# A change to a kernel

A Trainium2 kernel in Tile for eight cores. Each change is traced through the code before it is run; then its result is given, and at the end why.

## The inputs

From the reference program:

~~~python
kernel_name = 'mk_adj_ffn_d1_adj_r2_55d0ba'
~~~

The reference program's inputs, by name, type and shape, before any split over the cores:

~~~text
x: bfloat16 [4096, 256]
adj: bfloat16 [4096, 4096]
L0_gnn_W: bfloat16 [256, 256]
L0_gnn_b: bfloat16 [256]
L0_ffn_W_fc1: bfloat16 [512, 256]
L0_ffn_b_fc1: bfloat16 [512]
L0_ffn_W_in: bfloat16 [2048, 512]
L0_ffn_conv_w: bfloat16 [1024, 4]
L0_ffn_conv_b: bfloat16 [1024]
L0_ffn_W_xproj: bfloat16 [64, 1024]
L0_ffn_W_dt: bfloat16 [1024, 32]
L0_ffn_b_dt: bfloat16 [1024]
L0_ffn_A_log: bfloat16 [1024, 16]
L0_ffn_D: bfloat16 [1024]
L0_ffn_W_out: bfloat16 [512, 1024]
L0_ffn_W_fc2: bfloat16 [256, 512]
L0_ffn_b_fc2: bfloat16 [256]
~~~

## The kernel

This version passes the check below. Parts that the changes do not touch are left out, as marked.

~~~python
from concourse import mybir, bass
F32 = mybir.dt.float32
BF = mybir.dt.bfloat16
ALU = mybir.AluOpType
AF = mybir.ActivationFunctionType
ET = mybir.EngineType
AX = ("core_a", "core_b", "hbm")
RG = [list(range(8))]
NG = 4
SPLIT = (0, 3)
H = 512
def input_shard_spec():
# ... lines 13 to 21 left out
class Buf:
    def __init__(self, tag):
        self.tag, self.users, self.held = tag, [], False
# ... lines 25 to 27 left out
        self.opts, self.fn, self.deps, self.pos = opts, fn, deps, pos
        self.acq, self.rel, self.dma, self.lat, self.grp = acq, rel, dma, lat, grp
        self.start = self.end = self.done = None
        self.eng = None
class Sched:
# ... lines 33 to 35 left out
    def add(self, eng, cost, fn, deps=(), pos=0.0, acq=(), rel=(), dma=0, lat=0, grp=None, coll=False, behind=None):
        opts = eng if isinstance(eng, dict) else {eng: cost}
        n = Node(isinstance(eng, dict), opts, fn, [d for d in deps if d is not None], pos, list(acq), list(rel), dma, lat, grp)
        n.coll, n.behind = coll, behind
# ... lines 40 to 43 left out
    def run(self):
# ... lines 45 to 57 left out
        while pend:
# ... lines 59 to 73 left out
            for n in ready:
# ... lines 75 to 96 left out
                if n.dma:
                    s = max(n.end + n.lat, dmafree)
                    dmafree = s + n.dma / 333
                    n.done = dmafree + 400 + self.HOP + (n.dma / 333 if n.coll else 0)
                else:
                    n.done = n.end + n.lat + self.HOP
# ... lines 103 to 110 left out
                order.append(n)
# ... lines 112 to 115 left out
            if pend:
                if not events:
                    raise RuntimeError("no schedule: %s %s %s %s" % (used, lock, [(b.tag, [(u.fn.__code__.co_firstlineno, u.pos, u.done) for u in b.users]) for b in relq if b.tag == "m"], [(m.pos, m.fn.__code__.co_firstlineno, m.opts, [b.tag for b in m.acq]) for m in pend[:8]]))
# ... lines 119 to 121 left out
    def fits(self, n, used):
        need = {}
        for b in n.acq:
            need[b.tag] = need.get(b.tag, 0) + 1
        return not any(used[k] + v > self.caps[k] for k, v in need.items())
def kernel(tc, ins, outs):
    nc = tc.nc
    out = outs[0]
    x, adj = ins["x"], ins["adj"]
    Wg, bg = ins["L0_gnn_W"], ins["L0_gnn_b"]
    Wfc1, bfc1 = ins["L0_ffn_W_fc1"], ins["L0_ffn_b_fc1"]
    Win = ins["L0_ffn_W_in"]
    cw, cb_ = ins["L0_ffn_conv_w"], ins["L0_ffn_conv_b"]
    Wx, Wdt, bdt = ins["L0_ffn_W_xproj"], ins["L0_ffn_W_dt"], ins["L0_ffn_b_dt"]
# ... lines 136 to 144 stand in the diff
            tc.tile_pool(name="dr", bufs=1, space=bass.MemoryType.DRAM) as dr:
        def mt(shape, dt=F32, name="m"):
            return ps.tile(shape, dt, name=name, tag="m", bufs=CAP["m"])
        def wt(tag, shape, dt=BF, name=None):
            return sb.tile(shape, dt, name=name or tag, tag=tag, bufs=CAP[tag])
        def ct(name, shape, dt=F32):
            return sb.tile(shape, dt, name=name)
        idn = ct("idn", [128, 128], BF)
        nc.gpsimd.memset(idn[:], 0.0)
        nc.gpsimd.affine_select(out=idn[:], in_=idn[:], compare_op=ALU.not_equal, fill=1.0,
                                base=0, pattern=[[-1, 128]], channel_multiplier=1)
        ones = ct("ones", [128, 1], BF)
        nc.vector.memset(ones[:], 1.0)
        onesr = ct("onesr", [1, H], BF)
# ... lines 159 to 161 left out
        c40 = ct("c40", [128, 1])
        nc.vector.memset(c40[:], 40.0)
# ... lines 164 to 167 left out
        adjT = ct("adjT", [128, NG, 32, 128], BF)
        xs = ct("xs", [128, 32, 256], BF)
        xo = ct("xo", [128, NG, 256], BF)
        xso = ct("xso", [128, NG, 256], BF)
# ... lines 172 to 174 left out
        WgT = ct("WgT", [128, 2, 256], BF)
        bgb = ct("bgb", [128, 256], BF)
        bf2r = ct("bf2r", [1, 256], BF)
        Wuz = ct("Wuz", [128, 2, 256], BF)
        buz = ct("buz", [128, 2])
        dgw = ct("dgw", [128, 4, 128], BF)
        dgD = ct("dgD", [128, 128], BF)
        cbt = ct("cbt", [128, 1])
        WxT = ct("WxT", [128, 64], BF)
        Wd = ct("Wd", [128, 128], BF)
        bdr = ct("bdr", [1, 128], BF)
        Aneg = ct("Aneg", [128, 16])
        Wo = ct("Wo", [128, 8, 256], BF)
        hl = ct("hl", [128, 16])
        mv = ct("mv", [128, NG, 2])
        lnv = ct("lnv", [128, NG])
        lrs = ct("lrs", [128, NG])
        lsum = ct("lsum", [128, NG])
        cwn = ct("cwn", [128, 4], BF)
        cbn = ct("cbn", [128, 1], BF)
        dpn = ct("dpn", [128, 1], BF)
        wxn = ct("wxn", [64, 128], BF)
        wdn = ct("wdn", [128, 32], BF)
        aln = ct("aln", [128, 16], BF)
        bf1 = ct("bf1", [128, 4], BF)
        cwf = ct("cwf", [128, 4])
# ... lines 201 to 206 stand in the diff
            def op():
                o = mk()
                st["o"] = o
                st["cm"] = tc.collective(replica_groups=RG, shared_outs=[o[part]], sems=1)
                st["cc"] = st["cm"].__enter__()
            def trig():
                cc, o = st["cc"], st["o"]
                (sem,) = cc.sems
                inc = cc.remote_dma_broadcast_einops(o[part], src()[part], remote_sem=sem, **kw)
                cc.wait_inc(sem, inc, acquire=[o[part]])
                st["cm"].__exit__(None, None, None)
                R[key] = o
                R["trig", key] = cc.last_trigger
            cb = Buf("c")
            a = add("G", 60, op, list(opn_deps), pos, acq=list(acq) + [cb], lat=1200)
            n = add("G", 60, trig, list(deps) + [a], pos, rel=list(rel) + [cb], dma=nbytes, lat=500, coll=True)
            N[key] = n
            N["open", key] = a
            return n
        def load(q, fn, nbytes, pos, deps=(), acq=(), k=1):
            return add(q, 460 * k, fn, deps, pos, acq=acq, dma=nbytes, lat=1300)
        def rows(t, g, q, pidv):
            v = t[1024 * g:1024 * (g + 1), q].rearrange("(p r) f -> r p f", r=8)
            return v[bass.ds(pidv, 1)].rearrange("o p f -> (o p) f")
        add("A", 1300, lambda: nc.scalar.preload_act_table_set("natural_log_exp_and_others"), pos=-100)
        ld_xo = [load("A", lambda g=g: nc.scalar.dma_start(out=xo[:, g, :], in_=rows(x, g, slice(0, 256), pida)),
                      65536, -99) for g in range(NG)]
        anb, ld_an = {}, {}
        for g in range(NG):
            for hh in range(2):
                b = anb[g, hh] = Buf("bc")
                def f(g=g, hh=hh):
                    t = R["an", g, hh] = wt("bc", [128, 2048], name="an")
                    nc.sync.dma_start(out=t[:], in_=rows(adj, g, slice(hh * 2048, hh * 2048 + 2048), pid))
                ld_an[g, hh] = load("S", f, 512 << 10, -98, acq=[b])
        ld_xs = []
        for g in range(NG):
            def f(g=g):
                nc.sync.dma_start(out=xs[:, 8 * g:8 * g + 8, :],
                                  in_=x[1024 * g:1024 * g + 1024, :].rearrange("(p r) f -> p r f", r=8))
            ld_xs.append(load("S", f, 512 << 10, -97))
        stn = []
        for g in range(NG):
            def f(g=g):
                st = sb.tile([128, 6], F32, name="st", tag="st", bufs=2)
                nc.vector.bn_stats(st[:], xo[:, g, :])
                nc.vector.bn_aggr(mv[:, g, :], st[:])
# ... lines 254 to 258 left out
        for g in range(NG):
            for q in range(4):
                mb = Buf("m")
                def f(g=g, q=q):
                    tp = R["tp", g, q] = mt([128, 8, 128], BF, name="tp")
                    v = R["an", g, q // 2][:, (q % 2) * 1024:(q % 2 + 1) * 1024]
                    v = v.rearrange("p (i r) -> p r i", r=8)
                    for k in range(8):
                        nc.tensor.transpose(tp[:, k, :], v[:, k], idn[:])
                tn = add("T", 560, f, [ld_an[g, q // 2]], -96 + g * .01, acq=[mb], rel=[anb[g, q // 2]])
                def f2(e, g=g, q=q):
                    cp(e, adjT[:, g, q * 8:(q + 1) * 8, :], R["tp", g, q][:])
                evac[g, q] = add({"V": 640, "A": 920}, 0, f2, [tn], -96 + g * .01, rel=[mb])
            for q in range(4):
                def f(g=g, q=q):
                    if g == 0 and q == 0:
                        R["rs"] = ps.tile([128, NG], F32, name="rs", tag="g", bufs=1)
                    for jb in range(q * 8, q * 8 + 8):
                        nc.tensor.matmul(R["rs"][:, g:g + 1], lhsT=adjT[:, g, jb, :], rhs=ones[:],
                                         start=(jb == 0), stop=(jb == 31))
                rsn.append(add("T", 230, f, [evac[g, q]] + rsn[-1:], -96.5 + g * .01, acq=[rsb] if not rsn else []))
        def cp(e, o, i):
            if e == "A":
                nc.scalar.copy(o, i)
            else:
                ENG[e].tensor_copy(o, i)
        n1 = add("A", 220, lambda: nc.scalar.activation(lrs[:], R["rs"][:], AF.Ln, bias=onef[:]), rsn[-1:], -95, rel=[rsb])
        n_ds = add("A", 220, lambda: nc.scalar.activation(dself[:], lrs[:], AF.Exp, scale=-0.5), [n1], -94)
        n2 = add("V", 80, lambda: nc.vector.tensor_tensor(lsum[:], lnv[:], lrs[:], ALU.add), [n1, lnv_n], -95)
        n3 = add("A", 220, lambda: nc.scalar.activation(sc[:, :, 0], lsum[:], AF.Exp, scale=-0.5), [n2], -95)
        n4 = add("V", 80, lambda: nc.vector.scalar_tensor_tensor(sc[:, :, 1], mv[:, :, 0], -1.0, sc[:, :, 0],
                                                                 ALU.mult, ALU.mult), [n3], -95)
        n_sc = coll("scall", lambda: scall, lambda: sc, [n4], [], -95, 32768, repeat="R p c k -> S p R c k")
        wpos = -90
        nb = {}
        def wload(key, shape, mk, nbytes, deps, tag="bc"):
            b = nb[key] = Buf(tag)
            def f():
                t = R[key] = wt(tag, shape, name="wld")
                for o, i in mk(t):
                    d = nc.sync.dma_start(out=o, in_=i)
                    if key == "wgn":
                        tc.add_manual_dep(d.ins, R["trig", "scall"].ins.name, mybir.DependencyInfo(
                            mybir.DependencyClass.Sync, mybir.DependencyReason.DATA), reason="weights behind the scales")
            return load("S", f, nbytes, wpos, deps, acq=[b])
        def cload(pairs, nbytes, deps):
            def f():
                for o, i in pairs:
                    nc.sync.dma_start(out=o, in_=i)
            return load("S", f, nbytes, wpos, deps, k=len(pairs))
        l_wg = wload("wgn", [128, 2, 256], lambda t: [(t[:], Wg[:, :].rearrange("(a p) f -> p a f", p=128))], 131072, [n_sc])
        l_bg = cload([(bgb[:], bg[None, :].to_broadcast([128, 256]))], 65536, [n_sc])
        l_wu = wload("wu_n", [128, 2, 512], lambda t: [(t[:, 0, :], Win[bass.ds(pid * 128, 128), :]),
                                                       (t[:, 1, :], Win[bass.ds(pid * 128 + 1024, 128), :])], 262144, [n_sc])
        l_f1 = wload("fc1n", [128, 4, 256], lambda t: [(t[:], Wfc1[:, :].rearrange("(a p) f -> p a f", p=128))], 262144, [n_sc])
        l_s1 = cload([(bf1[:], bfc1[:].rearrange("(a p) -> p a", p=128)), (cwn[:], cw[:, :]),
                      (cbn[:], cb_[:, None])], 4096, [n_sc])
        l_s2 = cload([(wxn[:], Wx[:, :]), (wdn[:], Wdt[:, :]), (aln[:], Alog[:, :]), (bdr[:], bdt[None, :]),
                      (dpn[:], Dp[:, None])], 32768, [n_sc])
        xsn = []
        for b in range(32):
            def f(e, b=b):
                s0, s1 = scall[:, b % 8, b // 8, 0:1], scall[:, b % 8, b // 8, 1:2]
                if e == "A":
                    nc.scalar.activation(xs[:, b, :], xs[:, b, :], AF.Identity, bias=s1, scale=s0)
                else:
                    ENG[e].tensor_scalar(xs[:, b, :], xs[:, b, :], s0, s1, ALU.mult, ALU.add)
# ... lines 326 to 335 stand in the diff
                for k in range(2):
# ... lines 337 to 363 stand in the diff
                nc.vector.tensor_scalar(dgw[:, k, :], idn[:], cwf[:, k:k + 1], None, ALU.mult)
            nc.vector.tensor_copy(cbt[:], cbn[:])
        n_cw = add("V", 800, f, [l_s1], -75)
        def f():
            nc.vector.tensor_copy(dpf[:], dpn[:])
            nc.vector.tensor_scalar(dgD[:], idn[:], dpf[:], None, ALU.mult)
        n_dp = add("V", 350, f, [l_s2], -74)
        def f():
            t3 = R["tw3"] = mt([128, 64], BF, name="tw3")
            nc.tensor.transpose(t3[:], wxn[:], idn[0:64, 0:64])
        n_wx = pe_ev(100, f, {"V": 150, "A": 300}, lambda e: cp(e, WxT[:], R["tw3"][:]), [l_s2], -74)
        def f():
            t4 = R["tw4"] = mt([32, 128], BF, name="tw4")
            nc.tensor.transpose(t4[:], wdn[:], idn[:])
        def f2(e):
            cp(e, Wd[0:32, :], R["tw4"][:])
            cp(e, Wd[64:96, :], R["tw4"][:])
# ... lines 381 to 387 stand in the diff
            wpos = 0.1
            l_f2 = wload("fc2n", [128, 2, 512], lambda t: [(t[:], Wfc2[:, :].rearrange("(a p) m -> p a m", p=128))],
                         262144, [gate])
            n_wo.append(cload([(bf2r[:], bfc2[None, :])], 512, [gate]))
            l_wo = [wload(("won", j), [128, 4, 512], lambda t, j=j: [(t[:], Wout[:, j * 512:(j + 1) * 512].rearrange(
                "(a p) c -> p a c", p=128))], 524288, [gate]) for j in range(2)]
            def f():
                tw = R["tw5"] = mt([128, 4, 2, 128], BF, name="tw5")
# ... lines 396 to 403 stand in the diff
                    for j in range(2):
# ... lines 405 to 414 stand in the diff
        for g in range(NG):
            for k in range(2 if g in SPLIT else 1):
                OG[len(CH)] = ("og", g, k if g + 1 == NG else 0)
                CH.append((g, 64 * k, 64 if g in SPLIT else 128))
        def prep(c, p0, gate=None):
            gr, pr, RW = CH[c]
            T = 8 * RW
            nh_ = T // H
            sl = slice(pr, pr + RW)
            gb = Buf("g")
            prev = gate
            for q in range(4):
                for k in range(2):
                    def f(k=k, q=q):
                        if k == 0 and q == 0:
                            R["gs", c] = ps.tile([128, 2, RW], F32, name="gs", tag="g", bufs=1)
# ... lines 431 to 435 left out
                        if q == 3:
                            nc.tensor.matmul(gs[:, k, :], lhsT=xso[sl, gr, k * 128:(k + 1) * 128], rhs=idn[sl, sl],
                                             start=False, stop=True, skip_group_check=True)
                    prev = add("T", 500, f, [prev] + xsn[q * 8:q * 8 + 8] + ([xson[gr]] if q == 3 else []) +
                               [evac[gr, q]], p0 + .0001 * (k + 2 * q), acq=[gb] if k == 0 and q == 0 else [])
            p = p0 + .001
            gstb, mb = Buf("gst"), Buf("m")
            def f():
                R["gst", c] = wt("gst", [128, 2, RW])
                nc.scalar.copy(R["gst", c][:], R["gs", c][:])
            n = add("A", 270, f, [prev], p, acq=[gstb], rel=[gb])
            def f():
                xp = R["xp", c] = mt([128, 256], F32, name="xp")
                for k in range(2):
                    nc.tensor.matmul(xp[sl, :], lhsT=R["gst", c][:, k, :], rhs=WgT[:, k, :], start=(k == 0), stop=(k == 1))
            n = add("T", 260, f, [n, n_wg], p, acq=[mb], rel=[gstb])
            gtb, x1buf = Buf("gt"), Buf("x1")
            og, ogf = OG[c], OG[c] not in B
            x1buf = B[og] = B.get(og) or Buf("x1")
            def f():
# ... lines 456 to 459 left out
                x1 = R["x1", c] = R["x1", og]
                nc.vector.scalar_tensor_tensor(x1[sl], t[sl], 0.0, xo[sl, gr, :], ALU.max, ALU.add)
                st = sb.tile([128, 6], F32, name="st2", tag="st", bufs=2)
# ... lines 463 to 466 left out
            def f():
                rstd = R["rstd", c] = sb.tile([128, 1], F32, name="rstd", bufs=2)
                nc.scalar.activation(rstd[sl], R["m2", c][sl, 1:2], AF.Ln, bias=epst[sl])
                nc.scalar.activation(rstd[sl], rstd[sl], AF.Exp, scale=-0.5)
            n5 = add("A", 450, f, [n], p)
            xnb, mb2, xtb = Buf("xn"), Buf("m"), Buf("xt")
            def f():
                xn = R["xn", c] = wt("xn", [128, 256])
                nc.vector.tensor_scalar(xn[sl], R["x1", c][sl], R["m2", c][sl, 0:1], R["rstd", c][sl], ALU.subtract, ALU.mult)
            n = add("V", 320, f, [n5], p, acq=[xnb], rel=[x1buf])
            def f():
                xtp = R["xtp", c] = mt([128, 2, RW], BF, name="xtp")
                for k in range(2):
                    nc.tensor.transpose(xtp[:, k, :], R["xn", c][sl, k * 128:(k + 1) * 128], idn[sl, sl])
            n = add("T", 150, f, [n], p, acq=[mb2], rel=[xnb])
            def f():
                R["xt", c] = wt("xt", [128, 2, RW])
                nc.scalar.copy(R["xt", c][:], R["xtp", c][:])
# ... lines 485 to 489 left out
            def f():
                ur = R["ur", c] = wt("ur", [128, 3 + T])
# ... lines 492 to 495 left out
                    nc.gpsimd.tensor_copy(ur[:, 0:3], R["ur", c - 1][:, pT:pT + 3])
# ... lines 497 to 499 left out
            for h in range(nh_):
                mb = Buf("m")
                def f(h=h):
                    uu = R["uu", c, h] = mt([128, H], F32, name="uu")
                    for k in range(2):
                        nc.tensor.matmul(uu[:].rearrange("p (i r) -> p i r", r=8), lhsT=Wuz[:, k, 0:128],
                                         rhs=evh(h, k), start=(k == 0), stop=(k == 1))
                n = add("T", 500, f, [nev, n_uz], p, acq=[mb], rel=[evb])
                def f(h=h):
                    nc.scalar.activation(R["ur", c][:, 3 + h * H:3 + (h + 1) * H], R["uu", c, h][:], AF.Identity,
                                         bias=buz[:, 0:1])
# ... lines 511 to 517 left out
                def f(h=h):
                    cv = R["cv", c, h] = mt([128, H], F32, name="cv")
                    for k in range(4):
                        nc.tensor.matmul(cv[:], lhsT=dgw[:, k, :], rhs=R["ur", c][:, h * H + k:h * H + k + H],
                                         start=(k == 0), stop=(k == 3))
                N["cv", c, h] = add("T", 960, f, [N["uu", c, i] for i in range(h + 1)] + [n_cw], p, acq=[cvb[h]], rel=[urb])
            def f():
                R["us", c], R["zs", c] = wt("us", [128, T]), wt("zs", [128, 8, RW])
                nc.scalar.preload_act_table_set("silu_and_others")
# ... lines 527 to 530 left out
                def f(h=h):
                    nc.scalar.activation(R["us", c][:, h * H:(h + 1) * H], R["cv", c, h][:], AF.Silu, bias=cbt[:])
                usn.append(add("A", 580, f, [N["cv", c, h], nsw], p, rel=[cvb[h]], grp=g))
            N["us", c] = usn
            for h in range(nh_):
                mb = Buf("m")
                def f(h=h):
                    zz = R["zz", c, h] = mt([128, H], F32, name="zz")
                    for k in range(2):
                        nc.tensor.matmul(zz[:].rearrange("p (i r) -> p i r", r=8), lhsT=Wuz[:, k, 128:256],
                                         rhs=evh(h, k), start=(k == 0), stop=(k == 1))
                nz = add("T", 500, f, [nev, N["cv", c, nh_ - 1]], p + .0005 * (h + 1), acq=[mb], rel=[evb])
                def f(h=h):
                    nc.scalar.activation(R["zs", c][:, :, 64 * h:64 * h + 64].rearrange("p r i -> p i r"),
                                         R["zz", c, h][:].rearrange("p (i r) -> p i r", r=8), AF.Silu, bias=buz[:, 1:2])
                zsn.append(add("A", 580, f, [nz, nsw], p + .0005, rel=[mb], grp=g))
            mb = Buf("m")
            KP = 64 * nh_
            def f():
                xp = R["xpj", c] = mt([128, H], F32, name="xpj")
                for h in range(nh_):
                    nc.tensor.matmul(xp[64 * h:64 * h + 64, :], lhsT=WxT[:], rhs=R["us", c][:, h * H:(h + 1) * H],
                                     start=True, stop=True)
            n = add("T", 240 * nh_, f, usn + [n_wx], p, acq=[mb], rel=[usb])
            def f(e):
                R["P", c] = wt("P", [128, H])
                cp(e, R["P", c][0:KP], R["xpj", c][0:KP])
            n = add({"V": 600} if c < 1 else {"A": 580}, 0, f, [n], p, acq=[Pb], rel=[mb], grp=None if c < 1 else g)
            add("A", 1290, lambda: nc.scalar.preload_act_table_set("natural_log_exp_and_others"), usn + zsn + [n], p, grp=g)
            Gb = Buf("G")
            nG = coll(("G", c), lambda: wt("G", [128, 8, H]), lambda: R["P", c], [n], [usn[0]], p, 524288 * nh_,
                      acq=[Gb], rel=[Pb], part=slice(0, KP), repeat="R p t -> S p R t")
            mb, Sb = Buf("m"), Buf("S")
            B["S", c] = Sb
            def f():
                sp = R["sp", c] = mt([128, H], F32, name="sp")
                for r in range(8):
                    nc.tensor.matmul(sp[0:KP], lhsT=idn[0:KP, 0:KP], rhs=R["G", c][0:KP, r, :], start=(r == 0), stop=(r == 7))
            n = add("T", 2600, f, [nG], p, acq=[mb], rel=[Gb])
            def f():
                R["S", c] = wt("S", [128, H])
                nc.scalar.copy(R["S", c][0:KP], R["sp", c][0:KP])
            N["S", c] = n = add("A", 580, f, [n], p, acq=[Sb], rel=[mb])
# ... lines 574 to 658 stand in the diff
                        nc.scalar.copy(hl[:, s:s + 1], R["ht", ui, s][:, T - 1:T])
                    N["hl", ui, s] = add("A", 190, f, [ns], p0 + (s + 1) * dp, rel=[hb])
# ... lines 661 to 684 stand in the diff
            if first:
                B["yg", og] = Buf("yg")
            RO = RW * len(oc)
            i0, i1 = off // 8, (off + T) // 8
            w0 = i0 + (RW if c != oc[0] else 0)
            w1 = w0 + i1 - i0
            yv = lambda: R["y", ui][:].rearrange("p (i r) -> p r i", r=8)
            src = yv
# ... lines 693 to 699 stand in the diff
            def f(e):
                if first:
                    R["yg", og] = wt("yg", [128, 8, RO])
                ENG[e].tensor_tensor(R["yg", og][:, :, w0:w1], src(), R["zs", c][:, :, i0:i1], ALU.mult)
            N["yg", ui] = add({"V": 60 + 1080 * k} if final else {"V": 70 + 535 * k, "G": 140 + 1933 * k}, 0, f, [n],
                              -11 + c, rel=[yb if final else ysb, B["zs", c]], acq=[B["yg", og]] if first else [])
            if c == oc[-1] and off + T == 8 * RW:
                outp(og, RO, CH[oc[0]], -10 + c, [N["yg", i] for i in range(len(U)) if U[i][0] in oc], n_fin,
                     [N["x1", i] for i in oc])
        def outp(og, RW, ch, p, deps, early, x1n):
            gr, pr, _ = ch
            sl = slice(pr, pr + RW)
# ... lines 712 to 718 stand in the diff
                    nc.tensor.matmul(op[sl], lhsT=R["yr", og][:, r, :], rhs=Wo[:, r, :], start=(r == 0), stop=False)
                nc.tensor.matmul(op[sl], lhsT=onesr[:, 0:RW], rhs=bf2r[:], start=False, stop=True)
            n_op = add("T", 1100, f, [n] + n_wo, p, acq=[mb], rel=[yrb])
            def f():
# ... lines 723 to 750 stand in the diff
                if n.flex:
                    n.fn(n.eng)
                else:
                    n.fn()
~~~

## The check

Each version is built for the chip and then run in the instruction-level simulator with its race detector on. The run must end, and the outputs must be finite and agree with the reference within bounds. A version can fail by a data race, a semaphore race, a deadlock, NaN or inf, wrong values, a read of memory that it has not written, or a refusal by the build. The simulator fills memory that was never written with NaN and refuses most reads of bytes that still belong to an earlier tile. Tile gives a tile its slot at its first write; tiles of one tag take their slots in the order in which the code first writes them, while other ready work may be reordered; a deadlock over slots is found when the kernel is built.

## Change 1, to the kernel above

~~~diff
--- before.py
+++ after.py
@@ -136,9 +136,9 @@
     Alog, Dp = ins["L0_ffn_A_log"], ins["L0_ffn_D"]
     Wout, Wfc2, bfc2 = ins["L0_ffn_W_out"], ins["L0_ffn_W_fc2"], ins["L0_ffn_b_fc2"]
     ENG = {"V": nc.vector, "G": nc.gpsimd}
-    CAP = {"m": 3, "g": 1, "y": 2, "bc": 8, "at": 4, "bt": 3, "ht": 4, "pt": 3, "dl": 2, "du": 2, "ur": 2, "us": 3,
-           "zs": 3, "ev": 2, "G": 1, "P": 1, "S": 2, "e": 2, "x1": 4, "gst": 1, "gt": 1, "xn": 1, "xt": 1, "yg": 2,
-           "ys": 1, "yr": 1, "ob": 1, "oa": 1, "c": 1}
+    CAP = {"m": 3, "g": 1, "y": 2, "b": 2, "bc": 6, "at": 6, "ht": 5, "pt": 4, "dl": 2, "du": 2, "duT": 2, "BT": 2, "dg": 2,
+           "ur": 2, "us": 3, "zs": 3, "ev": 2, "G": 1, "P": 1, "S": 2, "e": 1, "x1": 4, "gst": 1, "gt": 1, "xn": 1, "xt": 1,
+           "yg": 2, "ys": 1, "yr": 1, "ob": 1, "c": 1}
     sd = Sched(CAP)
     add = sd.add
     with tc.sbuf_pool(name="sb", bufs=1) as sb, tc.psum_pool(name="ps", bufs=1) as ps, \
@@ -201,6 +201,10 @@
         dpf = ct("dpf", [128, 1])
         aex = ct("aex", [128, 16])
         nc.vector.memset(Wd[:], 0.0)
+        dgt = [ct(f"dgt{k}", [128, 4, 128, 16], BF) for k in range(2)]
+        for k in range(2):
+            for m in range(4):
+                nc.gpsimd.memset(dgt[k][:, m], 0.0)
         R, N = {}, {}
         def coll(key, mk, src, deps, opn_deps, pos, nbytes, acq=(), rel=(), part=slice(0, 128), **kw):
             st = {}
@@ -326,10 +330,10 @@
             xsn.append(add({"V": 260, "A": 493, "G": 540}, 0, f, [n_sc, ld_xs[b // 8]], -80 + .01 * b))
         xson = [add({"V": 260}, 0, lambda e, g=g: ENG[e].tensor_scalar(
             xso[:, g, :], xo[:, g, :], sc[:, g, 0:1], sc[:, g, 1:2], ALU.mult, ALU.add), [n4], -93 + g) for g in range(NG)]
-        def pe_ev(mmcost, mm, evcosts, ev, deps, pos, rel=()):
+        def pe_ev(mmcost, mm, evcosts, ev, deps, pos, rel=(), acq2=(), rel2=()):
             b = Buf("m")
             a = add("T", mmcost, mm, deps, pos, acq=[b], rel=rel)
-            return add(evcosts, 0, ev, [a], pos, rel=[b])
+            return add(evcosts, 0, ev, [a], pos, rel=[b] + list(rel2), acq=acq2)
         def f():
             tw = R["tw"] = mt([128, 2, 2, 128], BF, name="tw")
             for a in range(2):
@@ -337,27 +341,31 @@
                     nc.tensor.transpose(tw[:, k, a, :], R["wgn"][:, a, k * 128:(k + 1) * 128], idn[:])
         n_wg = pe_ev(260, f, {"V": 330, "A": 600}, lambda e: cp(e, WgT[:].rearrange("p k (a o) -> p k a o", a=2), R["tw"][:]),
                      [l_wg], -78, rel=[nb["wgn"]])
-        winT = sb.tile([128, 4, 2, 128], BF, name="winT")
         def f():
             tw = R["tw2"] = mt([128, 4, 2, 128], BF, name="tw2")
             for uz in range(2):
                 for m in range(4):
                     nc.tensor.transpose(tw[:, m, uz, :], R["wu_n"][:, uz, m * 128:(m + 1) * 128], idn[:])
-        n_wi = pe_ev(560, f, {"V": 640, "A": 920}, lambda e: cp(e, winT[:], R["tw2"][:]), [l_wu], -77, rel=[nb["wu_n"]])
+        wTb = Buf("bc")
+        def evw(e):
+            R["winT"] = wt("bc", [128, 4, 2, 128], name="wld")
+            cp(e, R["winT"][:], R["tw2"][:])
+        n_wi = pe_ev(560, f, {"V": 640, "A": 920}, evw, [l_wu], -77, rel=[nb["wu_n"]],
+                     acq2=[wTb])
         def f():
             wps = R["wps"] = mt([128, 2, 256], F32, name="wps")
             for k in range(2):
                 for m in range(4):
                     nc.tensor.matmul(wps[:, k, :], lhsT=R["fc1n"][:, m, k * 128:(k + 1) * 128],
-                                     rhs=winT[:, m, :, :].rearrange("p a b -> p (a b)"), start=(m == 0), stop=(m == 3))
-        n_uz = pe_ev(1000, f, {"V": 600, "A": 600}, lambda e: cp(e, Wuz[:], R["wps"][:]), [n_wi, l_f1], -76, rel=[nb["fc1n"]])
+                                     rhs=R["winT"][:, m, :, :].rearrange("p a b -> p (a b)"), start=(m == 0), stop=(m == 3))
+        n_uz = pe_ev(1000, f, {"V": 600, "A": 600}, lambda e: cp(e, Wuz[:], R["wps"][:]), [n_wi, l_f1], -76, rel=[nb["fc1n"], wTb])
         def f():
             bps = R["bps"] = mt([128, 2], F32, name="bps")
             for uz in range(2):
                 for m in range(4):
-                    nc.tensor.matmul(bps[:, uz:uz + 1], lhsT=winT[:, m, uz, :], rhs=bf1[:, m:m + 1],
+                    nc.tensor.matmul(bps[:, uz:uz + 1], lhsT=R["winT"][:, m, uz, :], rhs=bf1[:, m:m + 1],
                                      start=(m == 0), stop=(m == 3))
-        n_buz = pe_ev(250, f, {"V": 100, "A": 220}, lambda e: cp(e, buz[:], R["bps"][:]), [n_wi, l_s1], -76)
+        n_buz = pe_ev(250, f, {"V": 100, "A": 220}, lambda e: cp(e, buz[:], R["bps"][:]), [n_wi, l_s1], -76, rel=[wTb])
         def f():
             nc.vector.tensor_copy(cwf[:], cwn[:])
             for k in range(4):
@@ -381,7 +389,7 @@
         n_wd = pe_ev(100, f, {"V": 300}, f2, [l_s2], -73)
         n_ae = add("A", 220, lambda: nc.scalar.activation(aex[:], aln[:], AF.Exp), [l_s2], -73)
         n_an = add("V", 80, lambda: nc.vector.tensor_scalar(Aneg[:], aex[:], -1.0, None, ALU.mult), [n_ae], -73)
-        f2T = sb.tile([128, 4, 256], BF, name="f2T")
+        f2b = Buf("bc")
         n_wo = []
         def outw(gate):
             nonlocal wpos
@@ -396,8 +404,10 @@
                 for a in range(2):
                     for m in range(4):
                         nc.tensor.transpose(tw[:, m, a, :], R["fc2n"][:, a, m * 128:(m + 1) * 128], idn[:])
-            n_f2 = pe_ev(560, f, {"A": 920}, lambda e: cp(e, f2T[:], R["tw5"][:].rearrange("p m a o -> p m (a o)")),
-                         [l_f2], 0.2, rel=[nb["fc2n"]])
+            def ev2(e):
+                R["f2T"] = wt("bc", [128, 4, 256], name="wld")
+                cp(e, R["f2T"][:], R["tw5"][:].rearrange("p m a o -> p m (a o)"))
+            n_f2 = pe_ev(560, f, {"A": 920}, ev2, [l_f2], 0.2, rel=[nb["fc2n"]], acq2=[f2b])
             for cpr in range(4):
                 def f(cpr=cpr):
                     wop = R["wop", cpr] = mt([128, 2, 256], F32, name="wop")
@@ -405,10 +415,10 @@
                         for m in range(4):
                             cl = (cpr % 2) * 256 + j * 128
                             nc.tensor.matmul(wop[:, j, :], lhsT=R["won", cpr // 2][:, m, cl:cl + 128],
-                                             rhs=f2T[:, m, :], start=(m == 0), stop=(m == 3))
+                                             rhs=R["f2T"][:, m, :], start=(m == 0), stop=(m == 3))
                 n_wo.append(pe_ev(1000, f, {"A": 600},
                                   lambda e, cpr=cpr: cp(e, Wo[:, cpr * 2:cpr * 2 + 2, :], R["wop", cpr][:]),
-                                  [n_f2, l_wo[cpr // 2]], 0.2 + cpr * .05, rel=[nb["won", cpr // 2]]))
+                                  [n_f2, l_wo[cpr // 2]], 0.2 + cpr * .05, rel=[nb["won", cpr // 2], f2b]))
         B = {}
         OG = {}
         CH = []
@@ -574,85 +584,107 @@
             for h in range(nh_):
                 def f(h=h):
                     if h == 0:
-                        R["bcd", c] = dr.tile([32, T], BF, name=f"bcd{c}")
-                    nc.sync.dma_start(out=R["bcd", c][:, h * H:(h + 1) * H], in_=R["S", c][64 * h + 32:64 * h + 64, :])
-                N["bcd", c, h] = add("S", 460, f, [n], p, rel=[Sb], dma=32768, lat=1300)
-        def delta(ui, h, p):
-            c, off, T = U[ui]
-            o = h * H - off
-            first = o == 0
-            crit = ui == 0
-            if first:
-                B["dl", ui], B["du", ui] = Buf("dl"), Buf("du")
+                        R["bcd", c] = dr.tile([16, T], BF, name=f"bcd{c}")
+                    nc.sync.dma_start(out=R["bcd", c][:, h * H:(h + 1) * H], in_=R["S", c][64 * h + 48:64 * h + 64, :])
+                N["bcd", c, h] = add("S", 460, f, [n], p, rel=[Sb], dma=16384, lat=1300)
+        def delta(ui, p):
+            c, off = U[ui]
+            h = off // H
+            hs = slice(64 * h, 64 * h + 64)
+            us = slice(off, off + H)
+            B["dl", ui], dub, dTb = Buf("dl"), Buf("du"), Buf("duT")
+            B["duT", ui] = dTb
             mb, eb = Buf("m"), Buf("e")
             def f():
-                if first:
-                    R["dl", ui], R["du", ui] = wt("dl", [128, T], F32), wt("du", [128, T])
-                vp = R["vp", c, h] = mt([128, H], F32, name="vp")
-                S = R["S", c]
-                nc.tensor.matmul(vp[:], lhsT=Wd[64 * h:64 * h + 64, :], rhs=S[64 * h:64 * h + 64, :], start=True, stop=False)
+                vp = R["vp", ui] = mt([128, H], F32, name="vp")
+                nc.tensor.matmul(vp[:], lhsT=Wd[hs, :], rhs=R["S", c][hs, :], start=True, stop=False)
                 nc.tensor.matmul(vp[:], lhsT=bdr[:], rhs=onesr[:], start=False, stop=True)
-            n = add("T", 500, f, [N["S", c], n_wd, N.get(("vp", ui))], p, acq=[mb] + ([B["dl", ui], B["du", ui]] if first else []),
-                    rel=[B["S", c]])
-            N.setdefault(("vp", ui), n)
+            n = add("T", 500, f, [N["S", c], n_wd], p, acq=[mb], rel=[B["S", c]])
             def f1():
-                e = R["e", c, h] = wt("e", [128, H], F32)
-                nc.scalar.activation(e[:], R["vp", c, h][:], AF.Relu, bias=c40[:], scale=-1.0)
+                e = R["e", ui] = wt("e", [128, H], F32)
+                nc.scalar.activation(e[:], R["vp", ui][:], AF.Relu, bias=c40[:], scale=-1.0)
             def f2():
-                e = R["e", c, h]
+                e = R["e", ui]
                 nc.scalar.activation(e[:], e[:], AF.Exp, bias=c40[:], scale=-1.0)
             def f3():
-                e = R["e", c, h]
+                e = R["e", ui]
                 nc.scalar.activation(e[:], e[:], AF.Ln, bias=onef[:])
             n = add("A", 571, f1, [n], p, acq=[eb])
             n = add("A", 613, f2, [n], p)
             n = add("A", 613, f3, [n], p)
+            def f():
+                R["dl", ui] = wt("dl", [128, H], F32)
+                nc.vector.tensor_tensor(R["dl", ui][:], R["vp", ui][:], R["e", ui][:], ALU.max)
+            n = N["dl", ui] = add("V", 610, f, [n], p, rel=[mb, eb], acq=[B["dl", ui]])
             def f(e):
-                ENG[e].tensor_tensor(R["dl", ui][:, o:o + H], R["vp", c, h][:], R["e", c, h][:], ALU.max)
-            n = add({"V": 610}, 0, f, [n], p, rel=[mb, eb])
-            N["dl", ui] = N.get(("dl", ui), []) + [n]
-            def f(e):
-                ENG[e].tensor_tensor(R["du", ui][:, o:o + H], R["dl", ui][:, o:o + H],
-                                     R["us", c][:, h * H:(h + 1) * H], ALU.mult)
-            N["du", ui] = N.get(("du", ui), []) + [add({"V": 610} if crit else {"G": 1120}, 0, f, [n, N["us", c][h]], p,
-                                                      rel=[B["us", c]])]
+                R["du", ui] = wt("du", [128, H])
+                ENG[e].tensor_tensor(R["du", ui][:], R["dl", ui][:], R["us", c][:, us], ALU.mult)
+            n = N["du", ui] = add({"V": 610} if ui == 0 else {"G": 1120}, 0, f, [n, N["us", c][h]], p,
+                                  rel=[B["us", c], B["dl", ui]], acq=[dub])
+            def f():
+                t = R["dTp", ui] = mt([128, 4, 128], BF, name="dTp")
+                for m in range(4):
+                    nc.tensor.transpose(t[:, m, :], R["du", ui][:, 128 * m:128 * m + 128], idn[:])
+            def f2(e):
+                R["duT", ui] = wt("duT", [128, 4, 128])
+                cp(e, R["duT", ui][:], R["dTp", ui][:])
+            N["duT", ui] = pe_ev(300, f, {"A": 480}, f2, [n], p, rel=[dub], acq2=[dTb])
+            BTb, dgb = Buf("BT"), Buf("dg")
+            B["dg", ui] = dgb
+            def f():
+                t = R["BTp", ui] = mt([128, 4, 64], BF, name="BTp")
+                for m in range(4):
+                    nc.tensor.transpose(t[:, m, :], R["S", c][hs, 128 * m:128 * m + 128], idn[hs, hs])
+            def f2(e):
+                R["BT", ui] = wt("BT", [128, 4, 16])
+                cp(e, R["BT", ui][:], R["BTp", ui][:, :, 32:48])
+            n = pe_ev(240, f, {"V": 140} if ui == 0 else {"A": 250}, f2, [N["S", c]], p - (1 if ui == 0 else 0), rel=[B["S", c]],
+                      acq2=[BTb])
+            def f():
+                t = dgt[ui % 2][:]
+                (ps_, _), *_ = t.ap
+                nc.sync.dma_start(out=bass.AP(t.tensor, t.offset, [[ps_ + 16, 128], [2048, 4], [1, 16]]), in_=R["BT", ui][:])
+            N["dg", ui] = add("S", 460, f, [n], p, dma=50000, lat=1300, acq=[dgb], rel=[BTb])
         def scan(ui, p0, dp):
-            c, off, T = U[ui]
+            c, off = U[ui]
+            T = H
             RW = CH[c][2]
-            k = T / 1024
+            k = 0.5
             yb = Buf("y")
             final = ui + 1 == len(U)
-            def loads(g):
-                for w, base in (("Bt", 0), ("Ct", 16)):
-                    b = B[w, ui, g] = Buf("bc")
-                    def f(g=g, w=w, base=base):
-                        t = R[w, ui, g] = wt("bc", [128, 2, T], name=w)
-                        nc.sync.dma_start(out=t[:], in_=R["bcd", c][None, base + 2 * g:base + 2 * g + 2, off:off + T]
-                                          .to_broadcast([128, 2, T]))
-                    N[w, ui, g] = add("S", 460, f, [N["bcd", c, h] for h in range(2) if off <= h * H < off + T] +
-                                      [N.get(("scan", ui + (2 * g - 5) // 16, (2 * g - 5) % 16))],
-                                      p0 + (2 * g - 4) * dp + (0 if w == "Bt" else 2.5 * dp), acq=[b], dma=512 * T, lat=1300)
+            def load_c(g):
+                b = B["Ct", ui, g] = Buf("bc")
+                def f():
+                    t = R["Ct", ui, g] = wt("bc", [128, 4, T], name="Ct")
+                    nc.sync.dma_start(out=t[:], in_=R["bcd", c][None, 4 * g:4 * g + 4, off:off + T].to_broadcast([128, 4, T]))
+                N["Ct", ui, g] = add("S", 460, f, [N["bcd", c, off // H],
+                                                   N.get(("scan", ui + (4 * g - 5) // 16, (4 * g - 5) % 16))],
+                                     p0 + (4 * g - 5) * dp, acq=[b], dma=1024 * T, lat=1300)
             for s in range(16):
-                g, j = s // 2, s % 2
+                g, j = s // 4, s % 4
                 if j == 0:
-                    loads(g)
-                ab, bb, hb, pb = Buf("at"), Buf("bt"), Buf("ht"), Buf("pt")
+                    load_c(g)
+                ab, bb, hb, pb = Buf("at"), Buf("b"), Buf("ht"), Buf("pt")
                 def f(s=s):
                     at = R["at", ui, s] = wt("at", [128, T], F32)
                     nc.scalar.activation(at[:], R["dl", ui][:], AF.Exp, scale=Aneg[:, s:s + 1])
-                na = add("A", 190 + 850 * k, f, N["dl", ui] + [n_an], p0 + (s - 2) * dp, behind=N.get("exp"), acq=[ab], rel=[B["dl", ui]])
+                na = add("A", 615, f, [N["dl", ui], n_an], p0 + (s - 2) * dp, behind=N.get("exp"), acq=[ab],
+                         rel=[B["dl", ui]])
                 N["exp"] = na
-                def f(e, s=s, g=g, j=j):
-                    bt = R["bt", ui, s] = wt("bt", [128, T])
-                    ENG[e].tensor_tensor(bt[:], R["du", ui][:], R["Bt", ui, g][:, j, :], ALU.mult)
-                nb_ = add({"V": 70 + 535 * k, "G": 140 + 1933 * k}, 0, f, N["du", ui] + [N["Bt", ui, g]], p0 + (s - 1) * dp, behind=N.get("mul"),
-                          acq=[bb], rel=[B["du", ui], B["Bt", ui, g]])
+                def f(s=s):
+                    b = R["b", ui, s] = ps.tile([128, T], F32, name="b", tag="b", bufs=2)
+                    for m in range(4):
+                        nc.tensor.matmul(b[:, 128 * m:128 * m + 128], lhsT=R["duT", ui][:, m, :],
+                                         rhs=dgt[ui % 2][:, m, :, s], start=True, stop=True)
+                nb_ = add("T", 280, f, [N["duT", ui], N["dg", ui]], p0 + (s - 1) * dp, behind=N.get("mul"),
+                          acq=[bb], rel=[B["duT", ui], B["dg", ui]])
                 N["mul"] = nb_
                 def f(s=s):
                     ht = R["ht", ui, s] = wt("ht", [128, T])
                     init = 0.0 if ui == 0 else hl[:, s:s + 1]
-                    nc.vector.tensor_tensor_scan(ht[:], R["at", ui, s][:], R["bt", ui, s][:], init, ALU.mult, ALU.add)
-                ns = add("V", 60 + 2140 * k, f, [na, nb_, N.get(("hl", ui - 1, s))], p0 + s * dp, behind=N.get("scan"), acq=[hb], rel=[ab, bb])
+                    nc.vector.tensor_tensor_scan(ht[:], R["at", ui, s][:], R["b", ui, s][:], init, ALU.mult, ALU.add)
+                ns = add("V", 1120 if ui == 0 else 1180, f, [na, nb_, N.get(("hl", ui - 1, s))], p0 + s * dp,
+                         behind=N.get("scan"), acq=[hb], rel=[ab, bb])
                 N["scan", ui, s] = N["scan"] = ns
                 if not final:
                     def f(s=s):
@@ -661,24 +693,19 @@
                 def f(e, s=s, g=g, j=j):
                     pt = R["pt", ui, s] = wt("pt", [128, T])
                     ENG[e].tensor_tensor(pt[:], R["ht", ui, s][:], R["Ct", ui, g][:, j, :], ALU.mult)
-                vc = {"V": 70 + 535 * k}
-                nm = add(vc if final and s > 13 else {**vc, "G": 140 + 1933 * k}, 0, f, [ns, N["Ct", ui, g]],
+                vc = {"V": 338}
+                nm = add(vc if final and s > 13 else {**vc, "G": 1107}, 0, f, [ns, N["Ct", ui, g]],
                          p0 + (s + 1) * dp, acq=[pb], rel=[hb, B["Ct", ui, g]])
                 def f(s=s):
                     if s == 0:
                         R["y", ui] = ps.tile([128, T], F32, name="y", tag="y", bufs=2)
-                    y = R["y", ui]
-                    for q in range(T // H):
-                        nc.tensor.matmul(y[:, q * H:(q + 1) * H], lhsT=idn[:], rhs=R["pt", ui, s][:, q * H:(q + 1) * H],
-                                         start=(s == 0), stop=False)
+                    nc.tensor.matmul(R["y", ui][:], lhsT=idn[:], rhs=R["pt", ui, s][:], start=(s == 0), stop=False)
                 N["dbg", ui, s] = [na, nb_, ns, nm] + ([N["hl", ui, s]] if not final else [])
-                ny = add("T", 240 * T // H, f, [nm] + N.get(("y", ui), [])[:1], p0 + (s + 1.5) * dp, acq=[yb] if s == 0 else [], rel=[pb])
+                ny = add("T", 240, f, [nm] + N.get(("y", ui), [])[:1], p0 + (s + 1.5) * dp, acq=[yb] if s == 0 else [], rel=[pb])
                 N["y", ui] = N.get(("y", ui), []) + [ny]
             def f():
-                for q in range(T // H):
-                    nc.tensor.matmul(R["y", ui][:, q * H:(q + 1) * H], lhsT=dgD[:],
-                                     rhs=R["us", c][:, off + q * H:off + (q + 1) * H], start=False, stop=True)
-            n = add("T", 240 * T // H, f, N["y", ui] + [n_dp], -11 + c, rel=[B["us", c]])
+                nc.tensor.matmul(R["y", ui][:], lhsT=dgD[:], rhs=R["us", c][:, off:off + H], start=False, stop=True)
+            n = add("T", 240, f, N["y", ui] + [n_dp], -11 + c, rel=[B["us", c]])
             n_fin = n
             og, oc, o0 = OG[c], [i for i in range(len(CH)) if OG[i] == OG[c]], pos[c] - int(pos[c])
             first = c == oc[0] and off == 0
@@ -693,7 +720,7 @@
             if not final:
                 ysb = Buf("ys")
                 def f():
-                    R["ys", ui] = wt("ys", [128, 8, i1 - i0])
+                    R["ys", ui] = wt("ys", [128, 8, 64])
                     nc.scalar.copy(R["ys", ui][:], yv())
                 n = add("A", 190 + 850 * k, f, [n], -11 + c, rel=[yb], acq=[ysb])
                 src = lambda: R["ys", ui][:]
@@ -712,7 +739,7 @@
             yrb = Buf("yr")
             n = coll(("yr", og), lambda: wt("yr", [128, 8, RW]), lambda: R["yg", og], deps, [early], p, 2048 * RW,
                      acq=[yrb], rel=[B["yg", og]], rearrange="R p S t -> S p R t")
-            mb, obb, oab = Buf("m"), Buf("ob"), Buf("oa")
+            mb, obb, oab = Buf("m"), Buf("ob"), Buf("bc")
             def f():
                 op = R["op", og] = mt([128, 256], F32, name="op")
                 for r in range(8):
@@ -723,28 +750,25 @@
                 R["ob", og] = wt("ob", [128, 256])
                 nc.vector.tensor_tensor(R["ob", og][sl], R["op", og][sl], R["x1", og][sl], ALU.add)
             n2 = add("V", 340, f, [n_op, *x1n], p, acq=[obb], rel=[mb, B[og]])
-            n3 = coll(("oa", og), lambda: wt("oa", [128, 8, 256]), lambda: R["ob", og], [n2], [n], p, 4096 * RW,
+            n3 = coll(("oa", og), lambda: wt("bc", [128, 8, 256], name="oa"), lambda: R["ob", og], [n2], [n], p, 4096 * RW,
                       acq=[oab], rel=[obb], part=sl, repeat="R p f -> S p R f")
             t0 = 1024 * gr + (512 if pr else 0)
             def f():
                 nc.sync.dma_start(out=out[t0:t0 + 8 * RW, :].rearrange("(p r) f -> p r f", r=8), in_=R["oa", og][sl])
             add("S", 460, f, [n3], p, dma=4096 * RW, lat=1300, rel=[oab])
-        U = [(c, 0, 8 * ch[2]) for c, ch in enumerate(CH)]
+        U = [(c, off) for c, ch in enumerate(CH) for off in range(0, 8 * ch[2], H)]
         prep(0, -60)
         outw(N["S", 0])
-        delta(0, 0, -40)
+        delta(0, -40)
         pos = [(1024 * g + 8 * p) / 1024 for g, p, _ in CH]
         AHEAD = {0: [1, 2], 2: [3], 3: [4, 5]}
-        for ui, (c, off, T) in enumerate(U):
-            p0 = pos[c] + off / 1024
+        for ui, (c, off) in enumerate(U):
             if off == 0:
-                for i, c2 in enumerate(AHEAD.get(c, ())):
+                for c2 in AHEAD.get(c, ()):
                     prep(c2, -20 + c2, gate=N["us", c2 - 1][0] if c2 > 1 else N["ev", 0])
-            scan(ui, p0, T / 1024 / 16)
+            scan(ui, pos[c] + off / 1024, 1 / 32)
             if ui + 1 < len(U):
-                c2, o2, T2 = U[ui + 1]
-                for h in range(o2 // H, (o2 + T2) // H):
-                    delta(ui + 1, h, -19.5 + c2)
+                delta(ui + 1, -19.5 + U[ui + 1][0])
         order = sd.run()
         with tc.manual_schedule(engines={ET.PE, ET.Activation, ET.DVE, ET.Pool, ET.SP}):
             for n in order:
~~~

### Trace

1. The hunks, in order.
 - CAP: new tags `b` 2, `duT` 2, `BT` 2, `dg` 2. `bc` goes 8 to 6, `at` 4 to 6, `ht` 4 to 5, `pt` 3 to 4, `e` 2 to 1. `bt` and `oa` go.
 - `dgt`: two zeroed SBUF tiles [128, 4, 128, 16] BF.
 - `pe_ev` gains `acq2` and `rel2`.
 - `winT` and `f2T` become `bc` tiles.
 - `bcd` shrinks to 16 rows. `delta` works per 512-column unit and adds `duT`, `BT` and a DMA into `dgt`.
 - `scan`: the B product moves to PE and PSUM tag `b`; C loads carry four states.
 - `y` is one bank, `ys` has 64 columns, `oa` is tagged `bc`, and `U` is a list of pairs.

2. PSUM space. Before: `m` 3, `g` 1, and `y` 2 tiles of 1024 fp32 (4 KiB, two banks each), so 3+1+4 = 8 banks. After: `m` 3, `g` 1, `y` 2×1, `b` 2×1 = 8. The eight banks are exactly used.

3. SBUF space per partition.
 - Growth: `dgt` 2×16384 = 32768, `duT` 2×1024 = 2048, `BT` 2×128 = 256; 35072 in all.
 - Reductions: `bc` 8192, `at` 16384−12288 = 4096, `bt` 6144, `ht` 8192−5120 = 3072, `pt` 6144−4096 = 2048, `dl` 4096, `du` 2048, `e` 2048, `oa` 4096, `ys` 1024, `winT` 2048, `f2T` 2048; 40960 in all.
 - The kernel shrinks by 5888 bytes, so space is not a fault.

4. The arithmetic of the new product. `duT[:, m, :]` holds time t' on partitions and channel on columns. The rhs `dgt[ui % 2][:, m, :, s]` is [t', t] with element step 16. If it is diagonal with B[s, t'], then b[ch, 128m+t] = du[ch, t]·B[s, t]. That is the old `bt`, now kept in fp32.

5. Does the DMA write that diagonal? The tile row is 4·128·16 = 8192 elements, so `ps_` = 8192. The out pattern is `[[ps_ + 16, 128], [2048, 4], [1, 16]]`.
 - p=0, m=0: elements 0..15 of partition 0, which is t=0.
 - p=64, m=2: 1024+4096 = 5120, which is [64, m=2, t=64, s=0].
 - p=127, m=3: 2032+6144 = 8176..8191, the last 16 elements of the row.
 Nothing runs past the row. The source `BT` is [128, 4, 16], the same shape. Dim 0 alone moves the partition, and later dims stay inside the row, as the Trainium skill's DMA page demands. Its exactly-one-row rule on the SBUF page is for compute-engine operands; for a DMA's skewed dim 0 the skill does not say. This is the least usual operand of the change.

6. Are the off-diagonal elements defined? `nc.gpsimd.memset(dgt[k][:, m], 0.0)` covers all four m of both tiles. Later DMAs rewrite only the same diagonal positions, so zeros persist from unit to unit. The eight units alternate between the two tiles.

7. Who orders the reuse of `dgt[0]` between unit 0 and unit 2? Both tiles are ordinary tracked tiles. Even a tracker that ignored the skew would see offsets m·2048+0..15 on all partitions; the matmul for s reads offset m·2048+s, which intersects them. Read-after-write and write-after-read edges therefore arise. The `dg` Buf also holds two units at a time and is released by every matmul of a unit.

8. B and C rows. S has 64 rows per half: 32 for dt, 16 for B, 16 for C. The old code put rows 32..63 in `bcd` with C at base 16, so C is rows 48..63. The new DMA copies `64 * h + 48:64 * h + 64`, and `load_c(g)` reads rows 4g..4g+3, with j = s % 4. For s=0, 6, 15: (g, j) = (0,0), (1,2), (3,3). B comes from `BTp[:, :, 32:48]` after the transpose of S[hs]; for h=1 the identity block `idn[hs, hs]` sits on partitions 64..127, as the data does. Names and rows agree.

9. Operand legality. The transposes of BF data write BF PSUM tiles in aligned, even runs. Each `b` matmul writes 128 fp32 columns, and four fill one bank. Each carries start=True and stop=True; by the PSUM page this clears bits and not data, and no group is left open. The scan reads `at` from SBUF and `b` from PSUM, one PSUM tensor input, which VectorE allows. GpSimd touches only `dl`, `us`, `du`, `ht`, `Ct`, `pt` and the memset, all SBUF.

10. `y` accumulation. s=0 starts the bank, each later s depends on the first `ny`, and the `dgD` matmul depends on all. `b` lives in other banks, so its starts cannot clear `y`'s bits.

11. Unit bookkeeping. U = (0,0), (1,0), (2,0), (2,512), (3,0), (3,512), (4,0), (5,0). `prep` for chunks 1 and 2 runs at ui=0, chunk 3 at ui=2, chunks 4 and 5 at ui=4. `delta(4)` is called at ui=3 and `delta(6)` at ui=5, both after their S exists. For unit (2,512): i0=64, i1=128, w0=64, and `ys` has 64 columns. `outp` fires only when off+T == 8·RW. The carry `hl` now passes between halves of a chunk; each scan depends on `N["hl", ui-1, s]`.

12. `bc` with six slots. Eight `an` loads now wait for two releases, which come from transposes needing only `m`. The weights wgn, wu_n, fc1n plus `winT` need four. Later fc2n, two won and `f2T` need four beside Ct(0,0) and Ct(0,1), six in all. Were Ct(0,2) to take the last slot before `f2T`, it needs scan 3; Ct(0,0) then frees after s=3 without needing `f2T`. All readers of `winT` (wps and bps) and of `f2T` (four wop) release the Buf. This closes for the cases counted.

13. Can tag `m` lock, now that `vp` no longer takes `dl` first? With dl0 and dl1 held, vp2 holds `m` and `e`, vp3 and vp4 may hold the other two `m`. The release of dl0 needs du0 and the exps and scans of unit 0, with the C multiplies, hl copies and y matmuls that free their slots; none of these takes `m`, and duT0 and dg0 precede. dl2 then frees vp2's bank. dTp1 was possible earlier, and its position −18.5 is ahead of the −17.5 of vp2 and vp3. No cycle shows, though the picking lines of `run` are left out.

14. `oa` in `bc`. It is opened as a shared output through the same `coll` path as `G` and `yr`, whose single slots are also reused across chunks, so entry must wait for the earlier tenant. Only `[sl]` is written and only `[sl]` is sent out; the DMA releases `oab`.

15. Weighing. No definite fault was found. The riskiest new access is the skewed DMA into `dgt`; its bounds close at element 8191 and its order closes through the tracked tile. A residual risk is a slot cycle in `m` or `bc`, or a refusal of the skewed pattern. The forecast is a pass.

Verdict before the run: it passes the check (chance of passing: 75 in 100).

### Result

The version was refused by the build.

~~~text
ValueError: This dma_start's SBUF side shifts by 16 element(s) at each of the 128 steps of dimension 0. Over 64 or 128 partitions from partition 0 or 64 that is not supported. Issue one dma_start for each step of dimension 0. Refused (out, then in_) for APs dgt0_157 and BT_853 with shapes [128, 4, 16] and [128, 4, 16]; aps [[8208, 128], [2048, 4], [1, 16]] and [[64, 128], [16, 4], [1, 16]]
Generated at kernel.py:748
ant_traceback:   File "test.py", line 545, in test_kernel
_ret = kernel(tc, ins, outs)
File "kernel.py", line 898, in kernel
n.fn()
File "kernel.py", line 748, in f
nc.sync.dma_start(out=bass.AP(t.tensor, t.offset, [[ps_ + 16, 128], [2048, 4], [1, 16]]), in_=R["BT", ui][:])
I-859:  SP DMACopy wait:S[DVE_88]>=72 wait:S[DMAHW7_88]>=48 out=[sym_ap(dgt0_157)] in=[sym_ap(BT_853)] queue=qSPDynamicHW mode=Copy oob_is_err=True cce_op=AluOpType.bypass single_packet=False ant_dge_precooked=False  update:S[DMAHW7_88]+=16 layer=timed_kernel
~~~

## Trying a fix

The build refuses the DMA that fills `dgt0_157` from `BT_853`. Its destination has dim 0 `[8208, 128]`. A row of `dgt` holds 4·128·16 = 8192 elements, so `ps_ + 16` moves 16 elements along the row at each of 128 partitions. The source, `[64, 128]`, has whole-row steps and is not skewed. Step 5 checked where the elements land and left the legality of the skew open; step 15 kept it as a risk. The change's `bass.AP` line sets it off. A repair can place `BT` row q at `[q, :, q, :]` with no shift inside dim 0. One single-partition DMA for each q does so, as the message asks, and keeps the diagonal off the compute engines. No other printed DMA skews dim 0.

~~~diff
--- before.py
+++ after.py
@@ -642,7 +642,6 @@
                       acq2=[BTb])
             def f():
-                t = dgt[ui % 2][:]
-                (ps_, _), *_ = t.ap
-                nc.sync.dma_start(out=bass.AP(t.tensor, t.offset, [[ps_ + 16, 128], [2048, 4], [1, 16]]), in_=R["BT", ui][:])
+                for q in range(128):
+                    nc.sync.dma_start(out=dgt[ui % 2][q:q + 1, :, q, :], in_=R["BT", ui][q:q + 1])
             N["dg", ui] = add("S", 460, f, [n], p, dma=50000, lat=1300, acq=[dgb], rel=[BTb])
         def scan(ui, p0, dp):
~~~

Each destination is now a plain slice of shape [1, 4, 16], equal to its source, so no dim 0 is skewed. The 128 writes are disjoint and cover the same 8192 elements' diagonal; slots and space stay as they were. The new risk is the count: 8 units times 128 gives 1024 DMAs on the SP queue, all of which the matmuls must wait for. A fault in later, never built lines could also show. A pass is more likely than not. Chance of passing: 74 in 100.

The patched version passed the check.

The pass confirms that one-partition slices of `dgt` are accepted and that nothing behind the refusal fails; it was not run on a chip. The patch cures the fault for the check and keeps the B product on TensorE. It gives up the single DMA per unit for 128, while `add("S", 460, ...)` still schedules one. Multiplying `idn` by `BT`, as `dgw` is built from `idn`, is another place to mend, untested.

## Why change 1 failed

The deciding rule comes from the build's message: on the SBUF side of a `dma_start`, dimension 0 may not also shift along the row when it covers 64 or 128 partitions from partition 0 or 64. Before the change no such operand existed. `Bt` was loaded by a broadcast from the DRAM tile `bcd` into whole rows of a `bc` tile, and `bt` was an elementwise product of it with `du`, so nothing had to be laid out as a diagonal.

On a chip. The build refuses this version, so no program exists and nothing reaches a chip.

The trace in hindsight. Step 5 went wrong. It derived `ps_` = 8192 correctly and called the skewed pattern the least usual operand, but then tested only the bounds, the shape and the later dims. Its DMA rule concerns the later dims, not a dim 0 that also shifts inside the row, and it carried on as though an open question were permission. The printed pattern already showed the shift: 128 steps of one row plus 16 elements from partition 0, on an SBUF tile.

Step 15 did name "a refusal of the skewed pattern" as a residual risk, yet ranked it below a pass and paired it with a slot cycle. The patched version passed with the CAP counts and the slot order unchanged, so no such cycle was there. Step 7's claim about a tracker that ignores the skew stays untested, since the patched version has only plain slices. The byte sums of step 3 recount correctly to a 5888-byte shrink per partition. Step 9's list of what GpSimd touches is too short: the kernel also lets it form `yg` from `ys` and `zs`, scale `xs` and copy into `ur`. All of these are SBUF tiles, so its conclusion stands.

To carry over. When a change hand-builds an SBUF-side DMA pattern, compare the dim 0 step with the tile's row length. A remainder over 64 or 128 partitions from partition 0 or 64 is refused by the build even though every address lies inside the tile.
